# A change to a kernel

A Trainium2 kernel in Tile for eight cores. Each change is traced through the code before it is run; then its result is given, and at the end why.

## The inputs

From the reference program:

~~~python
kernel_name = 'mk_decoder_postln_d1_seqx_r4_727fcc'
~~~

The reference program's inputs, by name, type and shape, before any split over the cores:

~~~text
x: bfloat16 [8, 256, 256]
ctx_1024: bfloat16 [8, 256, 256]
L0_attn_Wqkv: bfloat16 [768, 256]
L0_attn_bqkv: bfloat16 [768]
L0_attn_Wo: bfloat16 [256, 256]
L0_attn_bo: bfloat16 [256]
L0_xattn_Wq: bfloat16 [256, 256]
L0_xattn_bq: bfloat16 [256]
L0_xattn_Wk: bfloat16 [256, 256]
L0_xattn_bk: bfloat16 [256]
L0_xattn_Wv: bfloat16 [256, 256]
L0_xattn_bv: bfloat16 [256]
L0_xattn_gamma: bfloat16 [256]
L0_xattn_beta: bfloat16 [256]
L0_ffn_w_router: bfloat16 [256, 8]
L0_ffn_wi: bfloat16 [8, 256, 1024]
L0_ffn_wo: bfloat16 [8, 1024, 256]
~~~

## The kernel

This version passes the check below.

~~~python
import numpy as np
import concourse.bass as bass
from concourse import mybir
BF = mybir.dt.bfloat16
F32 = mybir.dt.float32
I32 = mybir.dt.int32
U32 = mybir.dt.uint32
AF = mybir.ActivationFunctionType
ALU = mybir.AluOpType
AX = mybir.AxisListType
ALL8 = [list(range(8))]
CORES = ("core_a", "core_b", "hbm")
def input_shard_spec():
    return {
        "x": (CORES, None, None),
        "ctx_1024": (CORES, None, None),
        "L0_ffn_wi": (CORES, None, None),
        "L0_ffn_wo": (CORES, None, None),
    }
def kernel(tc, ins, outs):
    nc = tc.nc
    out = outs[0]
    with (
        tc.sbuf_pool(name="sb", bufs=1) as sb,
        tc.sbuf_pool(name="wk", bufs=4) as wk,
        tc.psum_pool(name="psc", bufs=1) as psc,
        tc.psum_pool(name="pst", bufs=4) as pst,
    ):
        def T(shape, dt, name):
            return sb.tile(shape, dt, name=name)
        def PS(shape, dt=F32):
            return pst.tile(shape, dt, name="ps", tag="ps")
        def bank(s, shape):
            return psc.tile(shape, F32, name="sc", tag="sc%d" % s)
        def mm(o, l, r, start, stop):
            nc.tensor.matmul(o, lhsT=l, rhs=r, start=start, stop=stop)
        def rows(ap):
            return ap.rearrange("(a p) f -> p a f", p=128)
        def load(eng, shape, name, src):
            t = T(shape, BF, name)
            eng.dma_start(out=t[:], in_=src)
            return t
        onesb = T([128, 256], BF, "onesb")
        nc.vector.memset(onesb[:], 1.0)
        brow = T([128, 5, 256], BF, "brow")
        nc.vector.memset(brow[:], 0.0)
        wq_src = ins["L0_attn_Wqkv"]
        x_n = load(nc.sync, [128, 2, 256], "x_n", rows(ins["x"][0]))
        wq_a = load(nc.scalar, [128, 2, 256], "wq_a", rows(wq_src[0:256, :]))
        wk_a = load(nc.sync, [128, 2, 256], "wk_a", rows(wq_src[256:512, :]))
        nc.scalar.preload_act_table_set("natural_log_exp_and_others")
        bcol = load(nc.sync, [128, 6], "bcol", ins["L0_attn_bqkv"].rearrange("(a p) -> p a", p=128))
        wv_a = load(nc.sync, [128, 2, 256], "wv_a", rows(wq_src[512:768, :]))
        c_n = load(nc.sync, [128, 2, 256], "c_n", rows(ins["ctx_1024"][0]))
        wx = {}
        nc.sync.dma_start(out=brow[0:1, 0, :], in_=ins["L0_attn_bqkv"][512:768].unsqueeze(0))
        nc.sync.dma_start(out=brow[0:1, 1, :], in_=ins["L0_xattn_bk"][:].unsqueeze(0))
        wx["k"] = load(nc.sync, [128, 2, 256], "wxk", rows(ins["L0_xattn_Wk"]))
        wx["v"] = load(nc.sync, [128, 2, 256], "wxv", rows(ins["L0_xattn_Wv"]))
        wo_a = load(nc.sync, [128, 2, 256], "wo_a", rows(ins["L0_attn_Wo"]))
        wx["q"] = load(nc.sync, [128, 2, 256], "wxq", rows(ins["L0_xattn_Wq"]))
        for i, k in ((2, "L0_xattn_bv"), (3, "L0_attn_bo"), (4, "L0_xattn_bq")):
            nc.sync.dma_start(out=brow[0:1, i, :], in_=ins[k][:].unsqueeze(0))
        bx = {k: brow[:, i, :] for i, k in enumerate(("sv", "k", "v", "o", "q"))}
        bqcol = load(nc.sync, [128, 2], "bqcol", ins["L0_xattn_bq"].rearrange("(a p) -> p a", p=128))
        gam = load(nc.sync, [128, 256], "gam", ins["L0_xattn_gamma"][:].partition_broadcast(128))
        bet = load(nc.sync, [128, 256], "bet", ins["L0_xattn_beta"][:].partition_broadcast(128))
        wr = load(nc.sync, [128, 2, 8], "wr", rows(ins["L0_ffn_w_router"]))
        wi = load(nc.sync, [128, 2, 1024], "wi", rows(ins["L0_ffn_wi"][0]))
        wo = load(nc.sync, [128, 8, 256], "wo", rows(ins["L0_ffn_wo"][0]))
        NEG = -1.0e30
        def sel(o, i, pattern, op, base, cm, fill=0.0):
            nc.gpsimd.affine_select(out=o, in_=i, pattern=pattern, compare_op=op, fill=fill, base=base, channel_multiplier=cm)
        zerob = T([128, 256], BF, "zerob")
        nc.vector.memset(zerob[:], 0.0)
        ident = T([128, 128], BF, "ident")
        sel(ident[:], onesb[:, 0:128], [[-1, 128]], ALU.is_equal, 0, 1)
        pi = T([128, 1], I32, "pi")
        nc.gpsimd.iota(pi[:], pattern=[[0, 1]], base=0, channel_multiplier=1)
        pb = T([128, 1], I32, "pb")
        nc.vector.tensor_single_scalar(out=pb[:], in_=pi[:], scalar=16, op=ALU.bitwise_and)
        mkE = T([128, 1], F32, "mkE")
        nc.vector.tensor_single_scalar(out=mkE[:], in_=pb[:], scalar=0.0, op=ALU.is_equal)
        mkO = T([128, 1], F32, "mkO")
        nc.vector.tensor_single_scalar(out=mkO[:], in_=pb[:], scalar=16.0, op=ALU.is_equal)
        ncau = T([128, 128], BF, "ncau")
        sel(ncau[:], zerob[:, 0:128], [[1, 128]], ALU.is_ge, 0, -1, NEG)
        nslf = T([128, 2, 2, 64], BF, "nslf")
        sel(nslf[:, 0, 0, :], zerob[:, 0:64], [[1, 64]], ALU.is_ge, 0, -1, NEG)
        nbnd = nslf[:, 0, 1, :]
        sel(nbnd, zerob[:, 0:64], [[-1, 64]], ALU.is_ge, -1, 1, NEG)
        sel(nbnd, nbnd, [[1, 64]], ALU.is_ge, 64, -1, NEG)
        nc.gpsimd.tensor_copy(out=nslf[:, 1, :, :], in_=nbnd.unsqueeze(1).to_broadcast([128, 2, 64]))
        va = T([128, 3, 16, 17], BF, "va")
        nc.gpsimd.memset(va[:, :, :, 16:17], 1.0)
        cva = T([128, 2, 16, 17], BF, "cva")
        nc.gpsimd.memset(cva[:, :, :, 16:17], 1.0)
        nhalf = T([128, 1], F32, "nhalf")
        nc.gpsimd.memset(nhalf[:], -0.5)
        epsb = T([128, 1], F32, "epsb")
        nc.gpsimd.memset(epsb[:], 1e-5)
        alow = T([128, 128], BF, "alow")
        negs = T([128, 128], BF, "negs")
        nc.gpsimd.memset(negs[:], -1.0)
        sel(alow[:], negs[:], [[-1, 128]], ALU.is_ge, -1, 1)
        iot = T([128, 160], BF, "iot")
        nc.gpsimd.iota(iot[:], pattern=[[1, 160]], base=1, channel_multiplier=0, allow_small_or_imprecise_dtypes=True)
        iot8 = T([128, 8], F32, "iot8")
        nc.gpsimd.iota(iot8[:], pattern=[[1, 8]], base=0, channel_multiplier=0, allow_small_or_imprecise_dtypes=True)
        scg = T([128, 32], F32, "scg")
        nc.gpsimd.memset(scg[:], 1.0)
        nc.gpsimd.memset(scg[:, 0:1], 0.0)
        nc.gpsimd.memset(scg[:, 16:17], 0.0)
        def evac(eng, o, i):
            if eng == "v":
                nc.vector.tensor_copy(out=o, in_=i)
            else:
                nc.scalar.copy(out=o, in_=i)
        def transp(dst, srcs, eng="v"):
            p = PS([128, len(srcs), 128], BF)
            for i, s in enumerate(srcs):
                nc.tensor.transpose(p[:, i, :], s, ident[:])
            evac(eng, dst, p[:])
        def blocks(t):
            return [t[:, a, b * 128:(b + 1) * 128] for b in range(2) for a in range(2)]
        def sq(t):
            return t[:].rearrange("p b (a t) -> p b a t", a=2)
        def proj_N(W, src, t0, bias=None):
            p = PS([128, 256])
            mm(p[:], src[:, 0, t0:t0 + 128], W[:, 0, :], True, False)
            mm(p[:], src[:, 1, t0:t0 + 128], W[:, 1, :], False, bias is None)
            if bias is not None:
                mm(p[:], onesb[:, 0:128], bias, False, True)
            return p
        def heads(ap):
            return ap.rearrange("p (h d) -> p h d", d=16)
        def warm(n, src):
            w = PS([128, 256])
            for i in range(n):
                mm(w[:], src[:, 0:128], src[:, 0:256], True, True)
        def tp(srcs):
            p = PS([128, len(srcs), 128], BF)
            for i, s in enumerate(srcs):
                nc.tensor.transpose(p[:, i, :], s, ident[:])
            return p
        def proj_t(W, src, t, cols, bias=None):
            n = cols.stop - cols.start
            p = PS([128, n])
            o = t * 128
            mm(p[:], W[:, 0, o:o + 128], src[:, 0, cols], True, False)
            mm(p[:], W[:, 1, o:o + 128], src[:, 1, cols], False, bias is None)
            if bias is not None:
                mm(p[:], bias[:, o:o + 128], onesb[:, 0:n], False, True)
            return p
        def drain(*gens):
            for g in gens:
                for _ in g:
                    pass
        def step(g, n=1):
            for _ in range(n):
                next(g, None)
        xT = T([128, 2, 256], BF, "xT")
        wqT = T([128, 2, 256], BF, "wqT")
        wkT = T([128, 2, 256], BF, "wkT")
        wvT = T([128, 2, 256], BF, "wvT")
        woT = T([128, 2, 256], BF, "woT")
        qT = T([128, 2, 256], BF, "qT")
        kE = T([128, 2, 256], BF, "kE")
        kO = T([128, 2, 256], BF, "kO")
        ALLT = slice(0, 256)
        KW = (0, 0, 64, 128)
        VW = (0, 0, 1, 2)
        pt = T([128, 4, 4, 2, 2, 64], BF, "pt")
        pc = T([128, 3, 4, 2, 2, 128], BF, "pc")
        hsel = T([128, 16, 128], BF, "hsel")
        mS = T([128, 2, 256], BF, "mS")
        mC = T([128, 2, 256], BF, "mC")
        def minus_max(o, h, mT, c0, n, stop):
            for i in range(2):
                mm(o, hsel[:, h, :], mT[:, i, c0:c0 + n], False, stop and i == 1)
        def self_mask(a, s):
            sc = bank(s, [128, 2, 2, 2, 64])
            m = nslf[:, a, :, :].unsqueeze(2).to_broadcast([128, 2, 4, 64])
            mm(sc[:].rearrange("p q t r c -> p q (t r) c"), ident[:], m, True, False)
            return sc
        def self_scores(a, s, sc, safe=False):
            r = slice(32 * s, 32 * s + 32)
            for t, par, q2 in [(t, par, q2) for t in range(2) for par in range(2) for q2 in range(2)]:
                qb = a * 2 + q2
                o = sc[:, q2, t, par, :]
                last = q2 + t + par == 3
                mm(o, (kE, kO)[par][r, t, KW[qb]:KW[qb] + 128], qT[r, t, qb * 64:qb * 64 + 64], False, last and not safe)
                if safe:
                    minus_max(o, t * 8 + s * 2 + par, mS, qb * 64, 64, last)
            nc.scalar.activation(out=pt[:, s, a * 2:a * 2 + 2, :, :, :], in_=sc[:], func=AF.Exp, scale=0.25)
        def cross_mask(ch, s):
            sc = bank(s, [128, 2, 2, 128])
            if ch != 1:
                mm(sc[:].rearrange("p t r c -> p (t r) c"), ident[:], ncau[:].unsqueeze(1).to_broadcast([128, 4, 128]), True, False)
            return sc
        def cross_scores(ch, s, sc, safe=False):
            kt, qt = ch // 2, (ch + 1) // 2
            r = slice(32 * s, 32 * s + 32)
            for t, par in [(t, par) for t in range(2) for par in range(2)]:
                last = ch == 1 or t + par == 2
                o = sc[:, t, par, :]
                mm(o, (ckE, ckO)[par][r, t, kt * 128:kt * 128 + 128], cqT[r, t, qt * 128:qt * 128 + 128], ch == 1, last and not safe)
                if safe:
                    minus_max(o, t * 8 + s * 2 + par, mC, qt * 128, 128, last)
            nc.scalar.activation(out=pc[:, ch, s, :, :, :], in_=sc[:], func=AF.Exp, scale=0.25)
        def stats_of(src):
            st = wk.tile([128, 6], F32, name="st")
            nc.vector.bn_stats(out=st[:], in_=src)
            mv = wk.tile([128, 2], F32, name="mv")
            nc.vector.bn_aggr(out=mv[:], in_=st[:])
            return mv
        def rstd_of(mv):
            rs = wk.tile([128, 1], F32, name="rs")
            nc.scalar.activation(out=rs[:], in_=mv[:, 1:2], func=AF.Ln, bias=epsb[:])
            nc.scalar.activation(out=rs[:], in_=rs[:], func=AF.Exp, scale=-0.5)
            return rs
        def normalize(dst, src, mv, rs):
            nc.vector.tensor_scalar(out=dst, in0=src, scalar1=mv[:, 0:1], scalar2=rs[:], op0=ALU.subtract, op1=ALU.mult)
        rzall = T([128, 4, 16], F32, "rzall")
        def weighted(dst, p, i):
            nc.vector.reciprocal(out=rzall[:, i, :], in_=p[:, :, 16])
            nc.vector.tensor_tensor(out=heads(dst), in0=p[:, :, 0:16], in1=rzall[:, i, :].unsqueeze(2).to_broadcast([128, 16, 16]), op=ALU.mult)
        def tp2(t, a):
            return tp([t[:, a, b * 128:(b + 1) * 128] for b in range(2)])
        y = T([128, 2, 256], BF, "y")
        yT = T([128, 2, 256], BF, "yT")
        x1 = T([128, 2, 256], BF, "x1")
        x1T = T([128, 2, 256], BF, "x1T")
        cqT = T([128, 2, 256], BF, "cqT")
        x1b = T([128, 2, 256], BF, "x1b")
        cq = T([128, 2, 256], BF, "cq")
        cT = T([128, 2, 256], BF, "cT")
        ckE = T([128, 2, 256], BF, "ckE")
        ckO = T([128, 2, 256], BF, "ckO")
        co = T([128, 2, 256], BF, "co")
        s2 = T([128, 2, 256], F32, "s2")
        x2 = T([128, 2, 256], BF, "x2")
        x2T = T([128, 2, 256], BF, "x2T")
        lg = T([128, 2, 8], F32, "lg")
        mx = T([128, 2, 8], F32, "mx")
        ix = T([128, 2, 8], U32, "ix")
        def self_tail(a, fill=lambda n, src: None):
            tk = slice(a * 128, a * 128 + 128)
            p = PS([128, 16, 17])
            for s in range(4):
                if s == 2:
                    yield
                for q2 in range(2):
                    qb = a * 2 + q2
                    for t in range(2):
                        for par in range(2):
                            h = t * 8 + s * 2 + par
                            mm(p[64 * q2:64 * q2 + 64, h, :], pt[:, s, qb, t, par, :], va[:, VW[qb], h, :], True, True)
            yield
            weighted(y[:, a, :], p, a)
            yield
            p = tp2(y, a)
            nc.vector.tensor_copy(out=yT[:, :, tk], in_=p[:])
            yield
            p = PS([128, 256])
            mm(p[:], ident[:], x_n[:, a, :], True, False)
            mm(p[:], onesb[:, 0:128], bx["o"], False, False)
            mm(p[:], yT[:, 0, tk], woT[:, 0, :], False, False)
            mm(p[:], yT[:, 1, tk], woT[:, 1, :], False, True)
            fill(2, xT[:, 0, :])
            yield
            mv = stats_of(p[:])
            rs = rstd_of(mv)
            yield
            normalize(x1[:, a, :], p[:], mv, rs)
            yield
            p = tp2(x1, a)
            nc.vector.tensor_copy(out=x1T[:, :, tk], in_=p[:])
            yield
            p0 = proj_t(wx["q"], x1T, 0, tk)
            p1 = proj_t(wx["q"], x1T, 1, tk)
            if a == 0:
                nc.scalar.activation(out=cqT[:, 0, tk], in_=p0[:], func=AF.Relu, bias=bqcol[:, 0:1])
            else:
                nc.vector.tensor_scalar(out=cqT[:, 0, tk], in0=p0[:], scalar1=bqcol[:, 0:1], scalar2=0.0, op0=ALU.add, op1=ALU.max)
            nc.vector.tensor_scalar(out=cqT[:, 1, tk], in0=p1[:], scalar1=bqcol[:, 1:2], scalar2=0.0, op0=ALU.add, op1=ALU.max)
            yield
        def cross_q(a):
            nc.gpsimd.tensor_tensor(out=x1b[:, a, :], in0=x1[:, a, :], in1=bet[:], op=ALU.add)
            p = proj_N(wx["q"], x1T, a * 128, bx["q"])
            nc.vector.tensor_scalar(out=cq[:, a, :], in0=p[:], scalar1=0.0, scalar2=None, op0=ALU.max)
        def cross_tail(a, fill=lambda n, src: None, other=iter(())):
            p = PS([128, 16, 17])
            for s in range(4):
                if s == 2:
                    yield
                for t in range(2):
                    for par in range(2):
                        h = t * 8 + s * 2 + par
                        for ch in ((0,), (2, 1))[a]:
                            mm(p[:, h, :], pc[:, ch, s, t, par, :], cva[:, ch // 2, h, :], ch != 1, ch != 2)
            yield
            weighted(co[:, a, :], p, 2 + a)
            nc.vector.tensor_tensor(out=co[:, a, :], in0=co[:, a, :], in1=cq[:, a, :], op=ALU.add)
            yield
            fill(12, co[:, a, :])
            mv = stats_of(co[:, a, :])
            rs = rstd_of(mv)
            step(other)
            nc.vector.scalar_tensor_tensor(out=s2[:, a, :], in0=co[:, a, :], scalar=mv[:, 0:1], in1=gam[:], op0=ALU.subtract, op1=ALU.mult)
            step(other)
            yield
            nc.vector.scalar_tensor_tensor(out=s2[:, a, :], in0=s2[:, a, :], scalar=rs[:], in1=x1b[:, a, :], op0=ALU.mult, op1=ALU.add)
            step(other)
            mv = stats_of(s2[:, a, :])
            rs = rstd_of(mv)
            step(other)
            yield
            normalize(x2[:, a, :], s2[:, a, :], mv, rs)
            yield
        def router(a):
            p = tp2(x2, a)
            nc.vector.tensor_copy(out=x2T[:, :, a * 128:a * 128 + 128], in_=p[:])
            yield
            p = PS([128, 8])
            for b in range(2):
                mm(p[:], x2T[:, b, a * 128:a * 128 + 128], wr[:, b, :], b == 0, b == 1)
            nc.vector.max_with_indices(out_max=mx[:, a, :], out_indices=ix[:, a, :], in_=p[:])
            nc.scalar.copy(out=lg[:, a, :], in_=p[:])
            yield
        def count_bad():
            f = rzall[:].rearrange("p i h -> p (i h)")
            cl = wk.tile([128, 64], F32, name="cl")
            nc.vector.tensor_scalar(out=cl[:], in0=f, scalar1=1e-25, scalar2=1e25, op0=ALU.max, op1=ALU.min)
            yield
            nc.vector.tensor_tensor(out=cl[:], in0=cl[:], in1=f, op=ALU.is_equal)
            yield
            bd = wk.tile([128, 1], F32, name="bd")
            nc.vector.tensor_reduce(out=bd[:], in_=cl[:], axis=AX.X, op=ALU.add)
            yield
            nc.vector.tensor_scalar(out=ix[:, 0, 7:8], in0=bd[:], scalar1=-1.0, scalar2=64.0, op0=ALU.mult, op1=ALU.add)
            yield
        x2all = T([128, 2, 8, 256], BF, "x2all")
        ixall = T([128, 8, 16], U32, "ixall")
        eid = T([128, 1], F32, "eid")
        M = T([128, 2, 2, 8], BF, "M")
        S = T([128, 32], F32, "S")
        Sc = T([128, 32], BF, "Sc")
        Pf = T([128, 2, 8], F32, "Pf")
        Pe = T([128, 16], BF, "Pe")
        Pall = T([128, 8, 16], BF, "Pall")
        disp = T([128, 16, 160], BF, "disp")
        einT = T([128, 2, 320], BF, "einT")
        hT = T([128, 8, 320], BF, "hT")
        eo = T([128, 2, 256], BF, "eo")
        eoR = T([64, 256], BF, "eoR")
        eoM = T([128, 2, 8, 256], BF, "eoM")
        eoRall = T([128, 4, 256], BF, "eoRall")
        lm = T([128, 2, 8], F32, "lm")
        pr_ = T([128, 2, 8], F32, "pr_")
        zs = T([128, 2], F32, "zs")
        gt = T([128, 2, 8], F32, "gt")
        Po = T([128, 8, 2], F32, "Po")
        cw = T([128, 2, 8, 160], BF, "cw")
        cwR = T([128, 2, 2, 8, 16], BF, "cwR")
        cwT = T([128, 2, 10, 128], BF, "cwT")
        o3 = T([128, 2, 256], BF, "o3")
        oall = T([128, 2, 8, 256], BF, "oall")
        badi = T([1, 1], I32, "badi")
        bsum = T([128, 1], F32, "bsum")
        bsb = T([128, 1], BF, "bsb")
        pidg = nc.gpsimd.partition_id()
        nc.gpsimd.tensor_copy(out=eid[:], in_=iot8[:, bass.ds(pidg, 1)])
        def exchanges():
            return tc.collective(
                replica_groups=ALL8,
                shared_outs=[t[:] for t in (x2all, ixall, Pall, eoM, eoRall, oall)],
                sems=9,
            )
        def sender(cc):
            nsem = iter(cc.sems)
            def bcast(dst, src, repeat="R p f -> S p R f", sizes=None):
                sem = next(nsem)
                inc = cc.remote_dma_broadcast_einops(dst, src, remote_sem=sem, repeat=repeat, sizes=sizes)
                cc.wait_inc(sem, inc, acquire=[dst])
            return bcast
        def moe(bcast, pid, pidt, first=False, fill=lambda n, src: None):
            bcast(ixall[:], ix[:].rearrange("p a k -> p (a k)"))
            bcast(x2all[:, 1, :, :], x2[:, 1, :])
            fill(12, x2[:, 1, :])
            nc.vector.tensor_tensor(out=lm[:], in0=lg[:], in1=mx[:, :, 0:1].to_broadcast([128, 2, 8]), op=ALU.subtract)
            nc.scalar.activation(out=pr_[:], in_=lm[:], func=AF.Exp)
            nc.vector.tensor_reduce(out=zs[:], in_=pr_[:], axis=AX.X, op=ALU.add)
            nc.vector.reciprocal(out=zs[:], in_=zs[:])
            nc.vector.tensor_tensor(out=gt[:], in0=pr_[:], in1=zs[:].unsqueeze(2).to_broadcast([128, 2, 8]), op=ALU.mult)
            nc.vector.tensor_scalar(out=M[:], in0=ixall[:].rearrange("p (g r) (a k) -> p g k r a", g=2, a=2)[:, :, 0:2, :, :], scalar1=eid[:], scalar2=None, op0=ALU.is_equal)
            Mf = M[:].rearrange("p g k j -> p (g k j)")
            nc.vector.tensor_tensor_scan(out=Sc[:], data0=scg[:], data1=Mf, initial=0.0, op0=ALU.mult, op1=ALU.add)
            p = PS([128, 32])
            mm(p[:], alow[:], Mf, True, False)
            mm(p[:], onesb[:, 0:128], Sc[:], False, True)
            fill(6, x2[:, 1, :])
            nc.vector.tensor_tensor(out=S[:], in0=p[:], in1=Mf, op=ALU.mult)
            Sv = S[:].rearrange("p (g k j) -> p g k j", g=2, k=2)
            nc.vector.tensor_tensor(out=Pf[:], in0=Sv[:, :, 0, :], in1=Sv[:, :, 1, :], op=ALU.add)
            nc.scalar.copy(out=Pe[:], in_=Pf[:].rearrange("p g j -> p (g j)"))
            bcast(Pall[:], Pe[:])
            order = (0, 2, 4, 6, 1, 3, 5, 7)
            for g in range(2):
                for n, j in enumerate(order):
                    d = disp[:, g * 8 + j, :]
                    if n == 3 or (n == 7 and g):
                        nc.scalar.activation(out=d, in_=iot[:], func=AF.Abs, scale=-1.0, bias=Pf[:, g, j:j + 1])
                        nc.scalar.activation(out=d, in_=d, func=AF.Relu, scale=-1.0, bias=1.0)
                    else:
                        nc.vector.tensor_scalar(out=d, in0=iot[:], scalar1=Pf[:, g, j:j + 1], scalar2=None, op0=ALU.is_equal)
            if first:
                nc.vector.tensor_reduce(out=bsum[:], in_=ixall[:, :, 7], axis=AX.X, op=ALU.add)
                nc.vector.tensor_scalar(out=bsb[:], in0=bsum[:], scalar1=0.0, scalar2=None, op0=ALU.is_gt)
            for g in range(2):
                p = [PS([128, 160]) for _ in range(2)]
                for n, j in enumerate(order):
                    r, a = g * 4 + j // 2, j % 2
                    for b in range(2):
                        mm(p[b][:], x2all[:, a, r, b * 128:b * 128 + 128], disp[:, g * 8 + j, :], n == 0, n == 7)
                for b in range(2):
                    evac("s" if b else "v", einT[:, b, g * 128:g * 128 + 128], p[b][:, 0:128])
                    evac("s" if b else "v", einT[:, b, 256 + g * 32:288 + g * 32], p[b][:, 128:160])
            nc.vector.tensor_copy(out=Po[:], in_=Pall[:, :, bass.ds(pid * 2, 2)])
            def weights(a):
                for e in range(8):
                    nc.vector.tensor_scalar(out=cw[:, a, e, :], in0=iot[:], scalar1=Po[:, e, a:a + 1], scalar2=gt[:, a, e:e + 1], op0=ALU.is_equal, op1=ALU.mult)
                    if e % 4 == 3:
                        yield
                nc.vector.tensor_copy(out=cwR[:, a, :, :, :], in_=cw[:, a, :, 128:160].rearrange("p e (i q) -> p i e q", i=2))
                yield
            def turn(a, half):
                p = PS([128, 5, 128], BF)
                for i in range(5):
                    k = half * 5 + i
                    s = cw[:, a, k, 0:128] if k < 8 else cwR[:, a, k - 8, :, :].rearrange("p e q -> p (e q)")
                    nc.tensor.transpose(p[:, i, :], s, ident[:])
                evac("s", cwT[:, a, half * 5:half * 5 + 5, :], p[:])
            w = [weights(a) for a in range(2)]
            for f in range(8):
                p = bank(f % 4, [128, 320])
                for b in range(2):
                    mm(p[:], wi[:, b, f * 128:f * 128 + 128], einT[:, b, :], b == 0, b == 1)
                h_f = hT[:, f, :]
                if f not in (1, 3, 6):
                    nc.scalar.activation(out=h_f, in_=p[:], func=AF.Relu)
                else:
                    nc.vector.tensor_scalar(out=h_f, in0=p[:], scalar1=0.0, scalar2=None, op0=ALU.max)
            if first:
                p = PS([1, 1])
                mm(p[:], bsb[:], onesb[:, 0:1], True, True)
                nc.vector.tensor_copy(out=badi[:], in_=p[:])
            drain(w[0])
            for c in range(3):
                n = (128, 128, 64)[c]
                p = PS([n, 256])
                for f in range(8):
                    mm(p[:], hT[:, f, c * 128:c * 128 + n], wo[:, f, :], f == 0, f == 7)
                evac("s", (eo[:, 0, :], eo[:, 1, :], eoR[:])[c], p[:])
                if c < 2:
                    bcast(eoM[:, c, :, :], eo[:, c, :])
                else:
                    bcast(eoRall[:], eoR[:], "R (x p) f -> S (R p) x f", {"x": 4, "p": 16})
            drain(w[1])
            turn(0, 0)
            turn(0, 1)
            p3 = [bank(a, [128, 256]) for a in range(2)]
            for a in range(2):
                mm(p3[a][:], ident[:], x2[:, a, :], True, False)
            turn(1, 0)
            turn(1, 1)
            fill(4, x2[:, 1, :])
            o_v = out.rearrange("r (a p) f -> a p r f", p=128)
            grp = pidt // 4
            for a in range(2):
                for e in range(8):
                    mm(p3[a][:], cwT[:, a, e, :], eoM[:, bass.ds(grp, 1), e, :].rearrange("p g f -> p (g f)"), False, False)
                for i in range(2):
                    mm(p3[a][:], cwT[:, a, 8 + i, :], eoRall[:, bass.ds(grp * 2 + i, 1), :].rearrange("p g f -> p (g f)"), False, i == 1)
            for a in range(2):
                mv = stats_of(p3[a][:])
                rs = rstd_of(mv)
                normalize(o3[:, a, :], p3[a][:], mv, rs)
                bcast(oall[:, a, :, :], o3[:, a, :])
                nc.sync.dma_start(out=o_v[a], in_=oall[:, a, :, :])
        pid = nc.vector.partition_id()
        pidt = nc.tensor.partition_id()
        ENG = mybir.EngineType
        with exchanges() as cc, tc.manual_schedule(engines={ENG.PE, ENG.Activation, ENG.DVE}):
            bcast = sender(cc)
            warm(13, onesb)
            p = tp(blocks(x_n))
            evac("v", sq(xT), p[:])
            p = tp(blocks(wq_a))
            evac("s", sq(wqT), p[:])
            p = tp(blocks(wk_a))
            evac("v", sq(wkT), p[:])
            q0, q1 = [proj_t(wqT, xT, t, ALLT) for t in range(2)]
            k0, k1 = [proj_t(wkT, xT, t, ALLT) for t in range(2)]
            nc.scalar.activation(out=qT[:, 0, :], in_=q0[:], func=AF.Identity, bias=bcol[:, 0:1])
            nc.vector.tensor_scalar(out=qT[:, 1, :], in0=q1[:], scalar1=bcol[:, 1:2], scalar2=None, op0=ALU.add)
            nc.vector.tensor_scalar(out=kE[:, 0, :], in0=k0[:], scalar1=mkE[:], scalar2=None, op0=ALU.mult)
            nc.vector.tensor_scalar(out=kO[:, 0, :], in0=k0[:], scalar1=mkO[:], scalar2=None, op0=ALU.mult)
            nc.scalar.activation(out=kE[:, 1, :], in_=k1[:], func=AF.Copy, scale=mkE[:])
            nc.scalar.activation(out=kO[:, 1, :], in_=k1[:], func=AF.Copy, scale=mkO[:])
            sc = [self_mask(0, s) for s in range(4)]
            p = tp(blocks(wv_a))
            evac("v", sq(wvT), p[:])
            for s in range(4):
                self_scores(0, s, sc[s])
            p = tp(blocks(c_n))
            evac("v", sq(cT), p[:])
            def self_v(i):
                p = proj_N(wvT, xT, 64 * i, bx["sv"])
                evac("v", va[:, i, :, 0:16], heads(p[:]))
            self_v(0)
            self_v(1)
            sc = [self_mask(1, 0)]
            self_v(2)
            sc += [self_mask(1, 1)]
            for s in range(2):
                self_scores(1, s, sc[s])
            t0, t1 = self_tail(0, warm), self_tail(1, warm)
            step(t0)
            p = tp(blocks(wo_a))
            evac("v", sq(woT), p[:])
            sc += [self_mask(1, s) for s in range(2, 4)]
            for s in range(2, 4):
                self_scores(1, s, sc[s])
            def ctx_k(t):
                p = proj_t(wx["k"], cT, t, ALLT, bx["k"])
                nc.scalar.activation(out=ckE[:, t, :], in_=p[:], func=AF.Relu, scale=mkE[:])
                nc.scalar.activation(out=ckO[:, t, :], in_=p[:], func=AF.Relu, scale=mkO[:])
            def ctx_v(i):
                p = proj_N(wx["v"], cT, i * 128, bx["v"])
                nc.vector.tensor_scalar(out=cva[:, i, :, 0:16], in0=heads(p[:]), scalar1=0.0, scalar2=None, op0=ALU.max)
            step(t0, 2)
            step(t1)
            ctx_k(0)
            step(t0)
            step(t1, 2)
            step(t0)
            step(t1)
            step(t0)
            step(t1)
            ctx_k(1)
            step(t0)
            step(t1)
            step(t0)
            sc = [cross_mask(0, s) for s in range(2)]
            step(t1)
            step(t0)
            sc += [cross_mask(0, s) for s in range(2, 4)]
            for s in range(4):
                cross_scores(0, s, sc[s])
            step(t1)
            sc = [cross_mask(2, 0)]
            step(t1)
            for i in range(2):
                ctx_v(i)
            sc += [cross_mask(2, s) for s in range(1, 4)]
            cb = count_bad()
            c0, c1 = cross_tail(0), cross_tail(1, warm, cb)
            for s in range(4):
                cross_scores(2, s, sc[s])
            cross_q(0)
            step(c0, 3)
            sc = [cross_mask(1, s) for s in range(4)]
            cross_scores(1, 0, sc[0])
            step(c0)
            for s in range(1, 4):
                cross_scores(1, s, sc[s])
            warm(4, xT[:, 0, :])
            cross_q(1)
            step(c1)
            warm(2, xT[:, 0, :])
            step(c0)
            step(c1)
            warm(6, xT[:, 0, :])
            step(c0)
            bcast(x2all[:, 0, :, :], x2[:, 0, :])
            r0, r1 = router(0), router(1)
            step(c1)
            step(r0)
            step(c1)
            step(r0)
            drain(c1, r1)
            moe(bcast, pid, pidt, True, warm)
        bad = nc.values_load(badi[0:1, 0:1])
        with tc.If(bad > 0):
            nc.gpsimd.memset(hsel[:], 1.0)
            nc.vector.memset(mS[:], 0.0)
            nc.vector.memset(mC[:], 0.0)
            sel(hsel[:], hsel[:], [[-1, 16], [0, 128]], ALU.is_equal, 0, 1)
            mq = T([128, 2, 2, 256], BF, "mq")
            for a in range(2):
                sel(mq[:, 0, a, :], zerob[:], [[-1, 256]], ALU.is_ge, a * 128, 1, NEG)
                nc.gpsimd.tensor_copy(out=mq[:, 1, a, :], in_=mq[:, 0, a, :])
                sel(mq[:, 0, a, :], mq[:, 0, a, :], [[1, 256]], ALU.is_ge, 63 - a * 128, -1, NEG)
            def row_max(a, q, kk, mask, mT):
                m = wk.tile([128, 16], F32, name="m")
                for t, s, par in [(t, s, par) for t in range(2) for s in range(4) for par in range(2)]:
                    h = t * 8 + s * 2 + par
                    r = slice(32 * s, 32 * s + 32)
                    p = PS([128, 256])
                    mm(p[:], ident[:], mask, True, False)
                    mm(p[:], q[r, t, a * 128:a * 128 + 128], kk[par][r, t, :], False, True)
                    nc.vector.tensor_reduce(out=m[:, h:h + 1], in_=p[:], axis=AX.X, op=ALU.max)
                nc.vector.tensor_scalar(out=m[:], in0=m[:], scalar1=-1.0, scalar2=None, op0=ALU.mult)
                hl = wk.tile([128, 2, 16], BF, name="hl")
                nc.vector.tensor_copy(out=hl[:, 0, :], in_=m[:])
                nc.vector.tensor_tensor(out=hl[:, 1, :], in0=m[:], in1=hl[:, 0, :], op=ALU.subtract)
                p = PS([16, 2, 128], BF)
                for i in range(2):
                    nc.tensor.transpose(p[:, i, :], hl[:, i, :], ident[:])
                nc.vector.tensor_copy(out=mT[0:16, :, a * 128:a * 128 + 128], in_=p[:])
            with exchanges() as cc:
                bcast = sender(cc)
                for a in range(2):
                    row_max(a, qT, (kE, kO), mq[:, 0, a, :], mS)
                    for s in range(4):
                        self_scores(a, s, self_mask(a, s), True)
                    drain(self_tail(a))
                    cross_q(a)
                for a in range(2):
                    row_max(a, cqT, (ckE, ckO), mq[:, 1, a, :], mC)
                for ch in range(3):
                    for s in range(4):
                        cross_scores(ch, s, cross_mask(ch, s), True)
                for a in range(2):
                    drain(cross_tail(a), router(a))
                bcast(x2all[:, 0, :, :], x2[:, 0, :])
                moe(bcast, pid, pidt)
~~~

## The check

Each version is built for the chip and then run in the instruction-level simulator with its race detector on. The run must end, and the outputs must be finite and agree with the reference within bounds. A version can fail by a data race, a semaphore race, a deadlock, NaN or inf, wrong values, a read of memory that it has not written, or a refusal by the build. The simulator fills memory that was never written with NaN and refuses most reads of bytes that still belong to an earlier tile. Tile gives a tile its slot at its first write; tiles of one tag take their slots in the order in which the code first writes them, while other ready work may be reordered; a deadlock over slots is found when the kernel is built.

## Change 1, to the kernel above

~~~diff
--- before.py
+++ after.py
@@ -303,7 +303,6 @@
             weighted(co[:, a, :], p, 2 + a)
             nc.vector.tensor_tensor(out=co[:, a, :], in0=co[:, a, :], in1=cq[:, a, :], op=ALU.add)
             yield
-            fill(12, co[:, a, :])
             mv = stats_of(co[:, a, :])
             rs = rstd_of(mv)
             step(other)
@@ -518,20 +517,6 @@
             def self_v(i):
                 p = proj_N(wvT, xT, 64 * i, bx["sv"])
                 evac("v", va[:, i, :, 0:16], heads(p[:]))
-            self_v(0)
-            self_v(1)
-            sc = [self_mask(1, 0)]
-            self_v(2)
-            sc += [self_mask(1, 1)]
-            for s in range(2):
-                self_scores(1, s, sc[s])
-            t0, t1 = self_tail(0, warm), self_tail(1, warm)
-            step(t0)
-            p = tp(blocks(wo_a))
-            evac("v", sq(woT), p[:])
-            sc += [self_mask(1, s) for s in range(2, 4)]
-            for s in range(2, 4):
-                self_scores(1, s, sc[s])
             def ctx_k(t):
                 p = proj_t(wx["k"], cT, t, ALLT, bx["k"])
                 nc.scalar.activation(out=ckE[:, t, :], in_=p[:], func=AF.Relu, scale=mkE[:])
@@ -539,56 +524,74 @@
             def ctx_v(i):
                 p = proj_N(wx["v"], cT, i * 128, bx["v"])
                 nc.vector.tensor_scalar(out=cva[:, i, :, 0:16], in0=heads(p[:]), scalar1=0.0, scalar2=None, op0=ALU.max)
-            step(t0, 2)
+            self_v(0)
+            self_v(1)
+            sc = [self_mask(1, s) for s in range(2)]
+            for s in range(2):
+                self_scores(1, s, sc[s])
+            sc += [self_mask(1, s) for s in range(2, 4)]
+            for s in range(2, 4):
+                self_scores(1, s, sc[s])
+            t0, t1 = self_tail(0, warm), self_tail(1, warm)
+            step(t0, 3)
+            p = tp(blocks(wo_a))
+            evac("v", sq(woT), p[:])
+            self_v(2)
+            step(t1)
+            step(t0)
+            step(t1)
+            step(t0)
+            step(t1)
+            step(t0)
             step(t1)
             ctx_k(0)
-            step(t0)
-            step(t1, 2)
-            step(t0)
-            step(t1)
-            step(t0)
-            step(t1)
-            ctx_k(1)
+            step(t1)
             step(t0)
             step(t1)
             step(t0)
             sc = [cross_mask(0, s) for s in range(2)]
-            step(t1)
             step(t0)
+            ctx_k(1)
             sc += [cross_mask(0, s) for s in range(2, 4)]
+            step(t1)
+            step(t1)
             for s in range(4):
                 cross_scores(0, s, sc[s])
             step(t1)
-            sc = [cross_mask(2, 0)]
-            step(t1)
             for i in range(2):
                 ctx_v(i)
-            sc += [cross_mask(2, s) for s in range(1, 4)]
-            cb = count_bad()
-            c0, c1 = cross_tail(0), cross_tail(1, warm, cb)
-            for s in range(4):
+            c0, c1 = cross_tail(0), cross_tail(1, warm, count_bad())
+            sc = [cross_mask(2, s) for s in range(2)]
+            cross_scores(2, 0, sc[0])
+            sc += [cross_mask(2, 2)]
+            cross_scores(2, 1, sc[1])
+            sc += [cross_mask(2, 3)]
+            for s in range(2, 4):
                 cross_scores(2, s, sc[s])
             cross_q(0)
             step(c0, 3)
             sc = [cross_mask(1, s) for s in range(4)]
-            cross_scores(1, 0, sc[0])
+            for s in range(2):
+                cross_scores(1, s, sc[s])
             step(c0)
-            for s in range(1, 4):
+            for s in range(2, 4):
                 cross_scores(1, s, sc[s])
             warm(4, xT[:, 0, :])
             cross_q(1)
             step(c1)
-            warm(2, xT[:, 0, :])
+            warm(4, xT[:, 0, :])
             step(c0)
             step(c1)
-            warm(6, xT[:, 0, :])
+            warm(4, xT[:, 0, :])
+            step(c1)
             step(c0)
             bcast(x2all[:, 0, :, :], x2[:, 0, :])
             r0, r1 = router(0), router(1)
-            step(c1)
+            warm(4, co[:, 1, :])
             step(r0)
             step(c1)
             step(r0)
+            warm(6, x2[:, 0, :])
             drain(c1, r1)
             moe(bcast, pid, pidt, True, warm)
         bad = nc.values_load(badi[0:1, 0:1])
~~~

### Trace

1. Hunks, in order.
 - `cross_tail`: `fill(12, co[:, a, :])` goes. That removes one `ps` tile and its matmuls.
 - After `self_v`: the block from `self_v(0)` to the second `self_scores` loop is removed. It touches `va`, `sc0`-`sc3`, `pt`, `woT` and `ps`.
 - After `ctx_v`: that block returns reordered. `self_v(2)` and the `wo_a` transposes come later, and the `t0`/`t1` steps interleave differently, with `ctx_k(0)`, `ctx_k(1)` and the cross masks moved among them.
 - Cross phase: `cross_mask(2, s)` alternates with `cross_scores(2, s)`. `cross_scores(1, s)` is split two and two around `step(c0)`.
 - End: warm counts change, `warm(4, co[:, 1, :])` and `warm(6, x2[:, 0, :])` are added, and `step(c1)` moves.

2. Do the generators still run to the end? `self_tail` has nine segments: 1 and 2 attention matmuls, 3 weighted, 4 yT, 5 output projection, 6 stats, 7 normalize, 8 x1T, 9 cqT. The new order is t0 1-3; wo; self_v(2); t1 1; t0 4; t1 2; t0 5; t1 3; t0 6; t1 4; ctx_k(0); t1 5; t0 7; t1 6; t0 8; masks (0,0) and (0,1); t0 9; ctx_k(1); masks (0,2) and (0,3); t1 7; t1 8; cross_scores(0); t1 9. Both generators reach 9.

3. Are the self-attention inputs written before they are read?
 - t0 segments 1 and 2 use `va[:, VW[qb], h, :]` with VW 0, written by `self_v(0)`, and `pt` for a=0, already scored.
 - t1 segment 1 uses VW[2]=1 and VW[3]=2. `self_v(2)` stands just before it, and `self_scores(1, s)` for s=0..3 all precede it.
 - `woT` is first read in t0 segment 5, after `evac("v", sq(woT), p[:])`.
 All are written first.

4. Cross inputs. `cross_scores(0, s)` reads `ckE`/`ckO` for t=0 and 1, so it needs both `ctx_k` calls. It also reads `cqT` for qt=0, from t0 segment 9. All three come earlier. `cross_scores(2, s)` reads qt=1, written by t1 segment 9. `cross_scores(1, s)` has kt=0 and qt=1, both present. `ctx_v` precedes c0 segment 1, which reads `cva`.

5. The `sc` banks have one buffer per tag.
 - `self_mask(1, 0)` waits for the exp of `self_scores(0, 0)`, already issued.
 - `cross_mask(0, s)` follows `self_scores(1, s)`.
 - For ch 2 the order is masks 0, 1; score 0; mask 2; score 1; mask 3; scores 2, 3. Each mask waits only on the exp of `cross_scores(0, s)`, which is earlier.
 - `cross_mask(1, s)` writes nothing. Its tile is first written in `cross_scores(1, s)`, after that bank's ch-2 exp is issued.
 No bank waits on later work, and each accumulation stays alone in its bank. Clearing written-bits for a bank by its first matmul, as the Trainium skill's PSUM page states, hits no other open group.

6. Can the four `ps` slots deadlock? Number the tiles from t0's attention output: 1 A0, 2 wo, 3 self_v(2), 4 A1, 5 tp2(y,0), 6 t0 projection, 7 warm, 8 tp2(y,1), 9 ctx_k(0), 10 t1 projection, 11 warm, 12 tp2(x1,0), 13 and 14 the `p0` and `p1` of t0 segment 9, 15 ctx_k(1).
 Tile 6 lives until t0 segment 7 and tile 10 until t1 segment 7. PE, Activation and DVE are held to code order by `tc.manual_schedule`.

7. Tile 10 against tile 6. When 10 is first written, t0's `normalize` is not yet issued, but 7, 8 and 9 have all their readers earlier in the code. Even if slot 6 were required, DVE reaches that normalize without anything after tile 10 on PE: it needs `rs` from Activation and follows the copy of tile 8. It closes either way.

8. Tile 14 against tile 10. Here slot policy matters.
 - Strict rotation would give tile 14 the slot of tile 10. DVE's read of `p1` in t0 segment 9, `nc.vector.tensor_scalar(out=cqT[:, 1, tk], in0=p1[:], ...`, stands before t1's `normalize` (segment 7) on DVE, and that normalize is what releases tile 10. That would be a cycle.
 - Tile's scheduler instead takes slots from a free pool. Tile 11 is a warm tile with no reader, released after its own PE matmuls. Tile 12 is released by the x1T copy and tile 13 by the Activation Relu, both independent of tile 14. So a slot other than tile 10's is available and PE proceeds.
 Tile 15 likewise has released slots to take. At most one long-lived tile is held here, so the cycle needs a rotation that the described allocator does not have. The margin is thinner than before, where t1 segment 7 came ahead of t0 segment 9.

9. `cross_tail` has six segments. c0: 1-3, 4, 5, 6. c1: 1, 2, 3, 4, then 5 and 6 by `drain(c1, r1)`.
 - `cq[:, 0]` is written by `cross_q(0)` before c0 segment 3; `cross_q(1)` precedes c1 segment 3.
 - c1 segment 1 needs `pc` for ch 2 and 1, all scored.
 - `bcast(x2all[:, 0, :, :], x2[:, 0, :])` follows c0 segment 6, which writes that half.
 - C1's `ps` tile is held across two warm tiles only.

10. `count_bad` is advanced twice in c1 segment 4 and twice in segment 5. Its `rzall` read follows c1 segment 3, so index 3 is filled. Its last piece writes `ix[:, 0, 7:8]` in segment 5, after r0's second step wrote `ix[:, 0, :]` through `max_with_indices`. The flag column survives, as needed by `ixall[:, :, 7]`.

11. New operands. `warm(4, co[:, 1, :])` reads `src[:, 0:128]` and `src[:, 0:256]` of a [128, 256] bf16 tile written by c1 segment 3, already issued. `warm(6, x2[:, 0, :])` reads what c0 segment 6 wrote. Both matmuls have K=128, M=128, N=256 into one bank and nothing reads the result. They are legal and finite.

12. The `wk` tiles have four buffers per tag. c0 segments 4 and 5, then c1 segments 4 and 5, take `mv` and `rs` in turn, and each reader comes within one segment of its writer. On the tails, `mv` and `rs` of t0 and t1 overlap only as two. No slot wait turns back on itself.

13. The removed `fill` carried no result and nothing waits on it. Broadcast order and the nine semaphores are unchanged: x2 half 0, ixall, x2 half 1, Pall, three expert outputs, two oall.

14. Weighing: data order closes everywhere. The riskiest place is `p1` of t0 segment 9 while the t1 projection still holds its slot; the warm tile's earlier release closes it under a free-pool allocator. The forecast is a pass, with a slot deadlock as the main alternative.

Verdict before the run: it passes the check (chance of passing: 64 in 100).

### Result

The version passed the check.

## Why change 1 passed

A near version read memory that it had not written, or went out of bounds:

~~~text
concourse.bass_interp.WorkerFailure: Worker process crashed during simulation: 1 (exit code 1), 2 (exit code 1), 3 (exit code 1), 4 (exit code 1), 5 (exit code 1), 6 (exit code 1), 7 (exit code 1), 8 (exit code 1)
Worker 1 raised RuntimeError: Attempt to read data for sbuf tensor va_175 (id: 32) accessed memory that's partially uninitialized
(The other workers' errors are in this exception's `raised`, and on stderr.)
~~~

From that version to this one:

~~~diff
--- before.py
+++ after.py
@@ -537,6 +537,6 @@
             p = tp(blocks(wo_a))
             evac("v", sq(woT), p[:])
-            step(t1)
             self_v(2)
+            step(t1)
             step(t0)
             step(t1)
~~~

The place that the near version breaks is the moved `self_v(2)`. It alone writes `va[:, 2, :, 0:16]`; the setup writes only the ones column, `nc.gpsimd.memset(va[:, :, :, 16:17], 1.0)`. The first segment of `self_tail(1, warm)` reads `va[:, VW[qb], h, :]` with qb 2 and 3, and `VW = (0, 0, 1, 2)` sends qb 3 to window 2. In this version `self_v(2)` stands directly before the first `step(t1)`, so the copy is traced as the earlier write and the matmul waits for it.

The near version differs only in having that `step(t1)` first. Its matmuls then read window 2 when 16 of each head's 17 columns are unwritten and one is set, which fits the message: `va_175` is "partially uninitialized". Tile orders accesses by the order the code makes them, so a read traced before its write gets no wait. That rule comes from the code's tracing and the Tile description; the message shows the result.

`self_tail(0, warm)` may run three segments earlier, since `VW` sends qb 0 and 1 to window 0, filled by `self_v(0)`. The rest closes likewise: `woT` is written before `step(t0)` reaches segment 5, both `ctx_k` calls precede `cross_scores(0, s)`, and both `ctx_v` calls precede the first step of `c0`.

On a chip. No chip run of this version is shown, and a pass in the simulator leaves that open.

The trace in hindsight. The forecast was right. Step 3 decided it: it maps qb 3 to window 2 and notes that `self_v(2)` "stands just before" t1's first segment, the order the near version swaps.

Step 5 holds: `cross_mask` skips its only matmul for ch 1 and so writes nothing, and that tile is first written in `cross_scores(1, s)`, after that bank's ch-2 exp is issued.

Step 12 is false in saying that `mv` and `rs` of t0 and t1 "overlap only as two": t0's `normalize` (segment 7) stands before t1's `stats_of` (segment 6), so they do not overlap at all. Its conclusion about the slots is unaffected.

Step 8 rests on the free-pool reading of slot allocation; the pass settles that no slot deadlock arises in this order, without showing which slot tile 14 took. Step 14 ranked that slot question as the riskiest place and did not mention the window 2 read, which the near version's run shows to be one swapped line away from a failure.

To carry over. When generator steps are moved ahead of the code that fills a partly initialised buffer, map each step's indices (here through `VW`) to the call that writes that slice, and check that the call stands before the step.
